# A change to a kernel

A Trainium2 kernel in raw Bass. Each change is traced through the code before it is run; then its result is given, and at the end why.

## The inputs

The reference program's inputs, by name, type and shape:

~~~text
L0_attn_x: float32 [2, 2048, 256]
L0_attn_Wq: float32 [256, 256]
L0_attn_bq: float32 [256]
L0_attn_Wk: float32 [256, 256]
L0_attn_bk: float32 [256]
L0_attn_Wv: float32 [256, 256]
L0_attn_bv: float32 [256]
L0_attn_Wo: float32 [256, 256]
L0_attn_bo: float32 [256]
L0_ffn_w1: float32 [8, 256, 128]
L0_ffn_b1: float32 [8, 128]
L0_ffn_w2: float32 [8, 128, 256]
L0_ffn_b2: float32 [8, 256]
L0_ffn_centroids: float32 [8, 256]
L0_ffn_w_route: float32 [8, 256]
L0_c: float32 [2, 256]
L0_wmod: float32 [256, 1536]
~~~

## The kernel

This version passes the check below. Parts that the changes do not touch are left out, as marked.

~~~python
import math
import concourse.bass as bass
from concourse import mybir
from contextlib import ExitStack
F32 = mybir.dt.float32
F32R = mybir.dt.float32r
ALU = mybir.AluOpType
ACT = mybir.ActivationFunctionType
AXX = mybir.AxisListType.X
P = 128
LN_EPS = 1e-5
DEN_EPS = 1e-6
NORM_EPS2 = 1e-24
GATE_MIN = 0.25
class Unit:
    def __init__(self, it, h, n_units, per_batch):
        self.it, self.h, self.n_units, self.per_batch = it, h, n_units, per_batch
    def plus(self, d):
        k = self.h + d
        return Unit(self.it + k // 2 if k // 2 else self.it, k % 2, self.n_units, self.per_batch)
    def __bool__(self):
        return not isinstance(self.it, int) or 0 <= 2 * self.it + self.h < self.n_units
    def nth(self, i):
        return isinstance(self.it, int) and 2 * self.it + self.h == i
    def count(self, n=1, c=0):
        return self.it * (2 * n) + (self.h * n + c)
    def tile(self, t):
        return self.it * 4 + (2 * self.h + t)
    def batch(self):
        return self.it // (self.per_batch // 2)
def wait(eng, sem, value):
# ... lines 32 to 40 stand in the diff
    NE, _, HID = w1.shape
    NC = E // P
    NT = S // P
    NU = NT // 2
    UPB = NU // B
# ... lines 46 to 50 left out
    with ctx:
        def sb(name, shape, dt=F32):
            return ctx.enter_context(nc.sbuf_tensor(name, shape, dt))
        def sem(name):
            return ctx.enter_context(nc.semaphore(name))
        def unit(u):
            return Unit(u // 2, u % 2, NU, UPB)
        def pipeline(eng, step, start, loop_from, loop_to, stop=NU):
            for u in range(start, loop_from):
                step(unit(u))
            with eng.Fori(loop_from // 2, loop_to // 2) as it:
                for h in range(2):
                    step(Unit(it, h, NU, UPB))
            for u in range(loop_to, stop):
                step(unit(u))
        x_sb = sb("x_sb", [P, NT, E])
        q_sb = sb("q_sb", [P, NT, E])
        ident = sb("ident", [P, P])
        ones_r = sb("ones_r", [P, P], F32R)
        ones_f = ones_r[:, :].bitcast(F32)
# ... lines 71 to 73 left out
        c_sb = sb("c_sb", [P, NC, B])
        c_exp = sb("c_exp", [P, NC, B])
        c_den = sb("c_den", [P, NC, B])
        c_rec = sb("c_rec", [P, NC, B])
        c_silu = sb("c_silu", [P, NC, B])
        early = sb("early", [P, NC * 6 * E])
        wmod_sb = early[:, :].rearrange("p (c n) -> p c n", c=NC)
        qz, m_f = (early[:, i * 2 * E:(i + 1) * 2 * E].rearrange("p (t e) -> p t e", t=2) for i in range(2))
        kv_b = early[:, 4 * E:4 * E + P].rearrange("p (c n) -> p c n", c=NC)
# ... lines 83 to 89 stand in the diff
        n_qkv = NC * 3 * E
        wqkv_hi, wqkv_lo = (setup_r[:, i * n_qkv:(i + 1) * n_qkv].rearrange("p (c n) -> p c n", c=NC) for i in range(2))
        wqkv_raw = q_sb[:, 0:NC * 3, :].rearrange("p (c k) e -> p c (k e)", c=NC)
        m_hi = sb("m_hi", [P, B, NC, E], F32R)
        m_lo = sb("m_lo", [P, B, NC, E], F32R)
        qz_hi = sb("qz_hi", [P, NC, E], F32R)
        qz_lo = sb("qz_lo", [P, NC, E], F32R)
# ... lines 97 to 116 stand in the diff
        w_hi = sb("w_hi", [P, 2 * NE, E], F32R)
        w_lo = sb("w_lo", [P, 2 * NE, E], F32R)
        w1_hi, w1_lo = (m[:, 0:NE, :].rearrange("p (c g) (k j) -> p c (g k) j", c=NC, k=E // HID)
                        for m in (w_hi, w_lo))
        w2_hi, w2_lo = (m[:, NE:2 * NE, :] for m in (w_hi, w_lo))
        b2_r = sb("b2_r", [P, E], F32R)
        route_r = sb("route_r", [P, NC, 4 * NE], F32R)
# ... lines 124 to 133 left out
        tr_f = sb("tr_f", [P, 2, NC, 2 * P])
        tr_hi = sb("tr_hi", [P, 2, NC, 2 * P], F32R)
        tr_lo = sb("tr_lo", [P, 2, NC, 2 * P], F32R)
# ... lines 137 to 153 left out
        g_second = sb("g_second", [P, 2])
        g_nat = sb("g_nat", [P, 2, 4 * NE])
        gT_f = sb("gT_f", [4 * NE, 2, 2 * P])
# ... lines 157 to 166 stand in the diff
        d_wo = sem("d_wo"); d_w = sem("d_w"); d_small = sem("d_small")
# ... lines 168 to 183 stand in the diff
        a_qk = sem("a_qk"); a_v = sem("a_v"); a_exp = sem("a_exp"); a_vs = sem("a_vs"); a_neg = sem("a_neg")
        a_fm = sem("a_fm"); a_kst = sem("a_kst"); a_kv = sem("a_kv"); a_acc = sem("a_acc")
        f_ksum = sem("f_ksum"); f_ksrow = sem("f_ksrow"); f_step = sem("f_step"); f_kvm = sem("f_kvm")
        f_m = sem("f_m"); f_m_read = sem("f_m_read"); f_ready = sem("f_ready")
        o_prod = sem("o_prod"); o_den = sem("o_den"); o_z = sem("o_z"); o_qz = sem("o_qz"); o_tp = sem("o_tp")
        o_hi = sem("o_hi"); o_lo = sem("o_lo"); o_y = sem("o_y"); o_x1 = sem("o_x1")
        e_st = sem("e_st"); e_stats = sem("e_stats"); e_eps = sem("e_eps"); e_pow = sem("e_pow")
# ... lines 191 to 197 stand in the diff
        e_hhi = sem("e_hhi"); e_hlo = sem("e_hlo"); e_hlo_v = sem("e_hlo_v")
        e_f2 = sem("e_f2"); e_yg = sem("e_yg"); e_y = sem("e_y")
        last_f2 = sem("last_f2"); last_scaled = sem("last_scaled"); last_y = sem("last_y")
        met_v = sem("met_v"); met_g = sem("met_g"); met_s = sem("met_s")
        def wait_alone(eng, met, on, value):
            wait(eng, on, value)
            if not isinstance(value, int):
                eng.sem_inc(met, 1)
        def lo_made(u, p):
            if p < 0:
                u, p = u.plus(-1), p + NP
            if u.nth(NU - 1) or u.nth(NU - 2):
# ... lines 210 to 216 stand in the diff
            return columns[:, b:b + 1] if isinstance(b, int) else columns[:, bass.ds(b, 1)]
        wmod_chunks = wmod.rearrange("(c p) n -> p c n", p=P)
        block = ctx.enter_context(nc.Block())
        @block.sync
        def _(sp):
            def load_x(it, h):
                t = it * 4 + 2 * h
                wait(sp, x_in[h], it * 16)
# ... lines 225 to 245 stand in the diff
            def store(u):
                wait(sp, e_y, u.count(1, 1))
                sp.dma_start(out_tiles[:, bass.ds(u.tile(0), 2), :],
                             x_sb[:, bass.ds(u.tile(0), 2), :]).then_inc(y_out[u.h], 16)
            def put_gates(u):
                wait(sp, e_gT, u.count(1, 1))
                sp.dma_start(g_dram[u.h, :, :], gT_f[0:NE, u.h, :]).then_inc(g_put, 16)
            def spread_gates(u, p):
                if p == 0:
                    wait(sp, g_put, u.count(16, 16))
                wait(sp, e_mul, u.count(NP, p + 1 - NP))
# ... lines 257 to 269 left out
            for t in range(2):
                sp.wait_ge(last_y, t + 1)
                sp.dma_start(out_tiles[:, NT - 2 + t, :], x_sb[:, NT - 2 + t, :]).then_inc(y_out[1], 16)
            sp.wait_ge(y_out[0], 16 * (NU // 2))
            sp.wait_ge(y_out[1], 16 * (NU // 2 + 1))
        @block.gpsimd
        def _(pool):
            gp = nc.gpsimd
            gp.memset(ident[:, :], 0.0).then_inc(const_step, 1)
            gp.memset(head_mask[:, :], 1.0).then_inc(const_step, 1)
# ... lines 280 to 291 left out
            gp.memset(k_sum[:, :, :], 0.0).then_inc(a_kst, 1)
            def make_rstd(u, eps, power, done):
                h = u.h
                gp.tensor_scalar(neg_mean[:, h, :], mv[:, h, :, 0], -1.0, None, ALU.mult)
                gp.tensor_scalar(var_eps[:, h, :], mv[:, h, :, 1], LN_EPS, None, ALU.add).then_inc(eps, 1)
                wait(pool, eps, u.count(1, 1))
                gp.tensor_tensor(rstd[:, h, :], var_eps[:, h, :], minus_half[:, 0:2], ALU.pow).then_inc(power, 1)
                wait(pool, power, u.count(1, 1))
                gp.tensor_tensor(neg_mr[:, h, :], neg_mean[:, h, :], rstd[:, h, :], ALU.mult).then_inc(done, 1)
# ... lines 301 to 304 left out
            def split_lo(u):
                h = u.h
                wait(pool, a_hi, u.count(1, 1))
                wait(pool, a_v, u.count(1, -1))
                gp.tensor_tensor(tr_lo[:, h, :, :], tr_f[:, h, :, :], tr_hi[:, h, :, :].bitcast(F32), ALU.subtract)\
                  .then_inc(a_lo, 1)
            def add_ksum(u):
                b = u.batch()
                for t in range(2):
                    wait(pool, a_fm, u.count(2, t + 1))
                    wait_alone(pool, met_g, a_kst, u.count(2, t + 1))
                    add = gp.tensor_tensor(k_sum[:, b, :], k_sum[:, b, :], k_sb[:, u.h, t, :], ALU.add)
                    add.then_inc(a_kst, 1)
# ... lines 318 to 324 stand in the diff
                    rstd_a(u.plus(2))
                if u.plus(1):
                    split_lo(u.plus(1))
# ... lines 328 to 340 stand in the diff
                if u.nth(5):
                    pool.wait_ge(f_ksrow, B)
                wait_alone(pool, met_g, o_z, u.count(1, 0))
                q4 = q_sb[:, bass.ds(u.tile(0), 2), :].rearrange("p t (h d) -> p t h d", d=D)
                ks = of_batch(ksum_row, u.batch()).rearrange("p o (h d) -> p o h d", d=D).to_broadcast([P, 2, NH, D])
                gp.tensor_tensor(prod[:, :, 0:D].rearrange("p (t h) d -> p t h d", t=2), q4, ks, ALU.mult)\
                  .then_inc(o_prod, 1)
            def make_qz(u):
# ... lines 349 to 353 left out
                gp.tensor_tensor(n4, q4, z4, ALU.mult).then_inc(o_qz, 1)
# ... lines 355 to 360 left out
            def norm_e(u):
                wait(pool, e_lgn, u.count(1, -1))
                wait_alone(pool, met_g, e_sq, u.count(2, 2))
                gp.tensor_scalar(h_n2[:, u.h, :], h_n2[:, u.h, :], NORM_EPS2, None, ALU.max).then_inc(e_n2, 1)
# ... lines 365 to 367 left out
            def lo_e(u, p):
# ... lines 369 to 372 left out
                gp.tensor_tensor(hid_lo[:, p, :, :], hid_g[:, p % 2, :, :], hid_hi[:, p, :, :].bitcast(F32),
                                 ALU.subtract).then_inc(e_hlo, 1)
            def exp_gates(u):
                wait(pool, e_top, u.count(1, 1))
                gp.tensor_tensor(second_by[:, :], top[:, :, 1], top[:, :, 0], ALU.subtract).then_inc(e_shift, 1)
                wait(pool, e_shift, u.count(1, 1))
                gp.tensor_tensor(g_second[:, :], euler[:, :], second_by[:, :], ALU.pow).then_inc(e_gexp, 1)
            def add_experts(u):
                wait_alone(pool, met_g, e_yg, u.count(1, 1))
                xt = x_sb[:, bass.ds(u.tile(0), 2), :]
                gp.tensor_tensor(xt, xt, y_g[:, :, :], ALU.add).then_inc(e_y, 1)
            def lo_gates(u):
# ... lines 385 to 391 left out
                gp.tensor_tensor(gT_r[32:32 + NE, u.h, :], gT_f[0:NE, u.h, :], gT_r[0:NE, u.h, :].bitcast(F32),
                                 ALU.subtract).then_inc(e_gTr, 1)
            def step_e(u):
# ... lines 395 to 417 left out
                if u.nth(-1):
                    for j in (3, 2, 1):
                        add_bo(unit(NU - j))
            def normalise_centroids():
# ... lines 422 to 429 stand in the diff
            step_a(unit(NU - 2))
            make_qz(u0)
            make_prod(unit(1))
            make_qz(unit(1))
            step_a(unit(NU - 1))
            rstd_e(u0)
# ... lines 436 to 442 left out
            pipeline(gp, step_e, -1, 2, NU - 6)
        @block.scalar
        def _(act):
            ac = nc.scalar
# ... lines 447 to 455 stand in the diff
                for t in range(2):
                    last = ac.activation(nat[:, u.h, t, :], x_sb[:, u.tile(t), :], ACT.Identity,
                                         bias=neg_mr[:, u.h, t:t + 1], scale=rstd[:, u.h, t:t + 1])
                last.then_inc(a_xn, 1)
            def modulate(u, b):
                wait(act, a_tp, u.count(1, 1))
                wait(act, a_lo, u.count(1, -1))
# ... lines 463 to 467 left out
            def negative_part(u, t):
                wait(act, a_qk, u.count(2, t + 1))
                ac.activation(e_sb[:, t, :], bank[2 + t][:, :], ACT.Relu, scale=-1.0).then_inc(a_neg, 1)
            def exp_qk(u, t):
                wait(act, a_neg, u.count(2, t + 1))
                ac.activation(e_sb[:, t, :], e_sb[:, t, :], ACT.Exp, scale=-1.0).then_inc(a_exp, 1)
# ... lines 474 to 478 left out
            def step_a(u):
                negative_part(u, 0)
                if u.plus(1):
                    modulate(u.plus(1), u.plus(1).batch())
                exp_qk(u, 0)
                negative_part(u, 1)
                exp_qk(u, 1)
                if u.plus(2):
                    normalise(u.plus(2))
                if not u.nth(NU - 1):
# ... lines 489 to 494 stand in the diff
            def hi_o(u):
                wait(act, o_tp, u.count(1, 1))
                wait(act, o_y, u.count(1, 0))
                ac.activation(qz_hi[:, :, :].rearrange("p c n -> p (c n)"), bank[0][:, :], ACT.Copy).then_inc(o_hi, 1)
# ... lines 499 to 519 left out
            def keep_gates(u):
                wait(act, e_gT, u.count(1, 1))
                wait(act, e_f2, u.count(NP, 1 - 2 * NP))
                ac.activation(gT_r[0:NE, u.h, :], gT_f[0:NE, u.h, :], ACT.Copy).then_inc(e_gThi, 1)
                ac.activation(gT_r[64:64 + NE, u.h, :], gT_f[0:NE, u.h, :], ACT.Copy).then_inc(e_gThi2, 1)
# ... lines 525 to 531 left out
            def hi_hid(u, p):
                wait(act, e_mul, u.count(NP, p + 1))
                wait(act, e_f2, u.count(NP, p + 1 - NP))
                ac.activation(hid_hi[:, p, :, :].rearrange("p j n -> p (j n)"),
                              hid_g[:, p % 2, :, :].rearrange("p j n -> p (j n)"), ACT.Copy).then_inc(e_hhi, 1)
# ... lines 537 to 570 left out
        def _(pe):
            te = nc.tensor
# ... lines 573 to 591 left out
            def qk(u, t):
                h = u.h
                if t == 0:
                    wait(pe, a_lo, u.count(1, 1))
                tok = slice(t * P, (t + 1) * P)
                wait(pe, a_fm, u.count(2, t - 1))
                te.matmul(bank[2 + t][:, :], ones_r[:, :], bqk_r[:, :], start=True, stop=False)
                for c in range(NC):
                    last = mm3(bank[2 + t][:, :], tr_hi[:, h, c, tok], tr_lo[:, h, c, tok],
                               wqkv_hi[:, c, 0:2 * E], wqkv_lo[:, c, 0:2 * E], False, c == NC - 1)
                last.then_inc(a_qk, 1)
# ... lines 603 to 610 stand in the diff
                    tok = slice(t * P, (t + 1) * P)
                    for c in range(NC):
                        last = mm3(bank[4 + h][:, t * E:(t + 1) * E], tr_hi[:, h, c, tok], tr_lo[:, h, c, tok],
                                   wqkv_hi[:, c, 2 * E:3 * E], wqkv_lo[:, c, 2 * E:3 * E], c == 0, c == NC - 1)
                last.then_inc(a_v, 1)
            def kv(u):
                h = u.h
                wait(pe, a_fm, u.count(2, 2))
# ... lines 619 to 625 stand in the diff
                            f = slice(c * P + half, c * P + half + 64)
                            last = te.matmul(kv_bank(u)[half:half + 64, c * 64:(c + 1) * 64], v_sb[:, h, t, f],
                                             k_sb[:, h, t, f], start=(t == 0), stop=(t == 1))
                last.then_inc(a_kv, 1)
            def step_a(u):
                qk(u, 0)
                if u.plus(1):
                    tp_a(u.plus(1))
                qk(u, 1)
                v(u)
                if u.plus(-1):
# ... lines 637 to 643 stand in the diff
                                     c_silu[:, c, :], start=(c == 0), stop=(c == NC - 1))
# ... lines 645 to 663 stand in the diff
            mod_rows(1)
            pe.wait_ge(cent_sq_ready, 1)
            for c in range(NC):
                last = te.matmul(bank[5][:, 0:NE], ones_f, cent_sq[:, c, :], start=(c == 0), stop=(c == NC - 1))
            last.then_inc(cent_done, 1)
            pipeline(te, step_a, 1, 2, NU - 4, NU - 3)
            def sum_k(b, to):
                pe.wait_ge(a_kst, 2 * UPB * (b + 1) + 1)
                te.matmul(to, ones_f, k_sum[:, b, :], start=True, stop=True).then_inc(f_ksum, 1)
# ... lines 673 to 688 left out
            def attend(u):
                b = u.batch()
                wait(pe, o_lo, u.count(1, 1))
                for t in range(2):
                    tok = slice(t * P, (t + 1) * P)
                    to = bank[0][:, t * E:(t + 1) * E]
# ... lines 695 to 702 left out
                transposes(nat[:, u.h, :, :], bank[0]).then_inc(e_tp, 1)
            def route(u):
# ... lines 705 to 716 stand in the diff
                wait(pe, e_mul, u.count(NP, p + 1 - NP))
                if u.nth(0) and p == 0:
                    pe.wait_ge(a_acc, NU + 1)
                if u.nth(0) and p == 2:
                    pe.wait_ge(f_m_read, B)
                for j in range(2):
                    e = 2 * p + j
                    to = bank[2 + p][:, 2 * P * j:2 * P * (j + 1)]
# ... lines 725 to 728 left out
            def second(u, p):
                wait(pe, *lo_made(u, p))
                if u.nth(0) and p == 0:
                    pe.wait_ge(f_ready, B)
                    pe.wait_ge(b2_ready, 1)
# ... lines 734 to 740 stand in the diff
                    if p == 0:
                        te.matmul(to, gT_r[:, u.h, tok], b2_r[:, :], start=(t == 0 or u.nth(NU - 1)), stop=False, skip_group_check=True)
                    for j in range(2):
                        e = 2 * p + j
                        last = mm3(to, hid_hi[:, p, j, tok], hid_lo[:, p, j, tok], w2_hi[:, e, :],
# ... lines 746 to 810 left out
        def _(dve):
            ve = nc.vector
            TT = ve.tensor_tensor
            for rows in (bqk_r[:, :], b2_r[:, :], gT_r[:, :, :], g_nat[:, :, :]):
                last = ve.memset(rows.bitcast(F32), 0.0)
            last.then_inc(zero_rows, 1)
            ve.memset(ones_r[:, :].bitcast(F32), 1.0).then_inc(ones_ready, 1)
            ve.memset(kv_acc[:, :, :, :], 0.0).then_inc(a_acc, 1)
            def stats_of(u, x_ready, st, done, pooled):
# ... lines 820 to 825 left out
                wait_alone(dve, met_v, st, u.count(1, 1))
# ... lines 827 to 829 left out
            def stats_a(u):
                stats_of(u, lambda: dve.wait_ge(x_in[u.h], (u.it + 1) * 16), a_st, a_stats, a_rstd)
            u0 = unit(0)
            stats_a(u0)
            dve.wait_ge(c_exp_ready, 1)
            ve.tensor_scalar(c_den[:, :, :], c_exp[:, :, :], 1.0, None, ALU.add).then_inc(silu_step, 1)
# ... lines 836 to 851 stand in the diff
            ve.tensor_scalar(mod_col[:, 2:4, :], mc[:, 2:4, :], 1.0, None, ALU.add).then_inc(modcol_ready, 1)
            def split_a(u):
# ... lines 854 to 856 left out
                ve.tensor_copy(tr_hi[:, h, :, :], tr_f[:, h, :, :]).then_inc(a_hi, 1)
            for c in range(NC):
                dve.wait_ge(qkv_step, c + 1)
# ... lines 860 to 878 stand in the diff
            def split_route():
                n = 2 * NE
                dve.wait_ge(cent_ready, 1)
                TT(route_raw[:, :, 0:NE], route_raw[:, :, 0:NE],
                   cent_rn[:, :].rearrange("p (o e) -> p o e", o=1).to_broadcast([P, NC, NE]), ALU.mult)\
                    .then_inc(route_step, 1)
                dve.wait_ge(route_step, 1)
                ve.tensor_copy(route_r[:, :, 0:n], route_raw).then_inc(route_step, 1)
# ... lines 887 to 919 stand in the diff
                if t == 0:
                    wait(dve, a_kv, u.count(1, -1))
                    wait(dve, a_kst, u.count(2, -1))
                ve.scalar_tensor_tensor(q_sb[:, u.tile(t), :], bank[2 + t][:, 0:E], 1.0, e_sb[:, t, 0:E],
                                        ALU.add, ALU.max)
                ve.scalar_tensor_tensor(k_sb[:, h, t, :], bank[2 + t][:, E:2 * E], 1.0, e_sb[:, t, E:2 * E],
                                        ALU.add, ALU.max).then_inc(a_fm, 1)
            def add_kv(u):
# ... lines 928 to 931 left out
                TT(acc, acc, kv_bank(u)[:, 0:P], ALU.add).then_inc(a_acc, 1)
            def split_weights(u):
                i = u.count(1, 0)
                if isinstance(i, int):
                    dve.wait_ge(d_w, 48)
                src = w_raw[:, bass.ds(i, 1), :]
                hi = w_hi[:, bass.ds(i, 1), :]
                ve.tensor_copy(hi, src).then_inc(w_hi_done, 1)
                wait(dve, w_hi_done, u.count(1, 1))
                TT(w_lo[:, bass.ds(i, 1), :], src, hi.bitcast(F32), ALU.subtract).then_inc(w_ready, 1)
            def step_a(u):
                if u.plus(-2):
                    add_kv(u.plus(-2))
                if not u.nth(0) and not u.nth(1):
                    split_weights(u)
                if u.plus(1):
# ... lines 948 to 970 stand in the diff
                dve.wait_ge(f_ksrow, b + 1)
                dve.wait_ge(a_acc, UPB * (b + 1) + 1)
                wait(dve, f_m, b)
                for c in range(NC):
                    for half in HALVES:
                        rows = slice(half, half + 64)
# ... lines 977 to 981 left out
                for half in HALVES:
                    rows = slice(half, half + 64)
# ... lines 984 to 996 left out
            def denominators(u):
                wait(dve, o_prod, u.count(1, 1))
                wait(dve, o_qz, u.count(1, 0))
                ve.tensor_reduce(den[:, :, :].rearrange("p t h -> p (t h)"), prod, axis=AXX, op=ALU.add).then_inc(o_den, 1)
                wait(dve, o_den, u.count(1, 1))
                ve.reciprocal(z[:, :, :], den[:, :, :]).then_inc(o_z, 1)
            def lo_o(u):
                wait(dve, o_hi, u.count(1, 1))
                TT(qz_lo[:, :, :].rearrange("p c n -> p (c n)"), bank[0][:, :],
                   qz_hi[:, :, :].rearrange("p c n -> p (c n)").bitcast(F32), ALU.subtract).then_inc(o_lo, 1)
            def add_attention(u):
                wait(dve, o_y, u.count(1, 1))
                if u.nth(0):
                    dve.wait_ge(a_bo, NU - 4)
                if u.nth(NU - 4):
                    dve.wait_ge(a_bo, NU)
                xt = x_sb[:, bass.ds(u.tile(0), 2), :]
                TT(xt, xt, bank[0][:, :].rearrange("p (t e) -> p t e", t=2), ALU.add).then_inc(o_x1, 1)
            def stats_e(u):
                def x_ready():
                    if u.nth(0):
                        dve.wait_ge(a_rstd, NU)
                    wait_alone(dve, met_v, o_x1, u.count(1, 1))
                stats_of(u, x_ready, e_st, e_stats, e_rstd)
            def modulate_e(u):
# ... lines 1022 to 1026 left out
                shift_b, cb = (of_batch(mod_row[:, :, k, :], b).to_broadcast([P, 2, E]) for k in (1, 2))
                TT(xn, xn, cb, ALU.mult).then_inc(e_xc, 1)
# ... lines 1029 to 1031 left out
                TT(nat[:, h, :, :], xn, shift_b, ALU.add).then_inc(e_h, 1)
            def lo_e(u):
                h = u.h
                wait(dve, e_hi, u.count(1, 1))
                TT(tr_lo[:, h, :, :].rearrange("p c n -> p (c n)"), bank[0][:, :],
                   tr_hi[:, h, :, :].rearrange("p c n -> p (c n)").bitcast(F32), ALU.subtract).then_inc(e_lo, 1)
            def gate(u, p):
# ... lines 1039 to 1042 left out
                TT(hid_g[:, s, :, :].rearrange("p j n -> p (j n)"), bank[2 + p][:, :],
                   g_bc[:, p, :, :].rearrange("p j n -> p (j n)"), ALU.mult).then_inc(e_mul, 1)
            def lo_hid(u, p):
                wait(dve, e_hhi, u.count(NP, p + 1))
                wait(dve, e_f2, u.count(NP, p + 1 - NP))
                TT(hid_lo[:, p, :, :], hid_g[:, p % 2, :, :], hid_hi[:, p, :, :].bitcast(F32), ALU.subtract)\
                    .then_inc(e_hlo_v, 1)
# ... lines 1050 to 1063 stand in the diff
                wait(dve, e_top, u.count(1, 1))
                TT(first_of[:, :, :], logit, top[:, :, 0:1].to_broadcast([P, 2, NE]), ALU.is_ge)
                TT(second_of, logit, top[:, :, 1:2].to_broadcast([P, 2, NE]), ALU.is_ge).then_inc(e_gstep, 1)
            def gates_b(u):
                wait(dve, e_gstep, u.count(G, 1))
# ... lines 1069 to 1072 left out
                last.then_inc(e_gstep, 1)
                wait(dve, e_gstep, u.count(G, 2))
                ve.tensor_reduce(g_sum[:, :], g_sel, axis=AXX, op=ALU.add).then_inc(e_gstep, 1)
                wait(dve, e_gstep, u.count(G, 3))
                ve.reciprocal(g_rec[:, :], g_sum[:, :]).then_inc(e_gstep, 1)
                wait(dve, e_gstep, u.count(G, 4))
                rec = g_rec[:, :].rearrange("p (t o) -> p t o", o=1).to_broadcast([P, 2, NE])
                TT(g_nat[:, :, 0:NE], g_sel, rec, ALU.mult).then_inc(e_gnat, 1)
# ... lines 1081 to 1083 left out
                wait(dve, e_gnat, u.count(1, 1))
                for q in range(4):
                    to = gT_f[:, u.h, :].rearrange("k (t q j) -> k t q j", t=2, q=4)[:, :, q, :]
                    last = ve.transpose(to, g_nat[32 * q:32 * (q + 1), :, :])
                last.then_inc(e_gT, 1)
            def scale_experts(u):
                b = u.batch()
                wait(dve, e_f2, u.count(NP, NP))
                wait(dve, e_y, u.count(1, 0))
                TT(y_g, bank[6][:, :].rearrange("p (t e) -> p t e", t=2),
                   of_batch(mod_row[:, :, 3, :], b).to_broadcast([P, 2, E]), ALU.mult).then_inc(e_yg, 1)
            def at_end(u):
                return u.nth(NU - 1) or u.nth(NU - 2)
            def step_e(u):
# ... lines 1098 to 1113 left out
                if at_end(u):
                    lo_hid(u, 1)
                if u.plus(2):
                    modulate_e(u.plus(2))
                if u.plus(3):
# ... lines 1119 to 1129 stand in the diff
                if u:
                    gate(u, 3)
                if at_end(u):
# ... lines 1133 to 1138 stand in the diff
            split_m(0, bank[1])
            step_a(unit(NU - 2))
            denominators(u0)
            lo_o(u0)
# ... lines 1143 to 1160 left out
            for t in range(2):
                dve.wait_ge(last_f2, t + 1)
                TT(y_g[:, t, :], sums(unit(NU - 1), t), mod_row[:, B - 1, 3, :], ALU.mult).then_inc(last_scaled, 1)
                dve.wait_ge(last_scaled, t + 1)
                xt = x_sb[:, NT - 2 + t, :]
                TT(xt, xt, y_g[:, t, :], ALU.add).then_inc(last_y, 1)
def kernel(**inputs):
# ... lines 1168 to 1171 left out
    B, S, E = a["attn_x"].shape
# ... lines 1173 to 1195 left out
~~~

## The check

Each version is built for the chip and then run in the instruction-level simulator with its race detector on. The run must end, and the outputs must be finite and agree with the reference within bounds. A version can fail by a data race, a semaphore race, a deadlock, NaN or inf, wrong values, a read of memory that it has not written, or a refusal by the build. The simulator fills memory that was never written with NaN and refuses most reads of bytes that still belong to an earlier tile. The race detector takes semaphore waits and drains, with what follows from them, as order. Queue order serves between TensorE's matmuls and transposes, except in the row-tile case below; on another engine it does not order a compute instruction's write after an earlier compute instruction's read, whatever the distance. It also counts as data races, when nothing orders them, two engines on one PSUM bank and 32-partition quadrant, reads included; two matmuls from different row tiles of one tiling mode into one bank and quadrant; and two Pool instructions in which different Q7 cores both read or both write the same 16 partitions, the cores being counted from each operand's start partition. A wait on an engine's compute instruction covers its earlier compute instructions. Most reads of SBUF or PSUM bytes last written under another tensor's name are refused, padding included.

## Change 1, to the kernel above

~~~diff
--- before.py
+++ after.py
@@ -32,9 +32,8 @@
     if isinstance(value, int) and value <= 0:
         return
     eng.wait_ge(sem, value)
-MODROW_STEPS = 4
 HALVES = (0, 64)
-N_SMALL = 4
+N_SMALL = 5
 def adaln_block(nc, x, wqkvT, rows, cols, woT, w1, w2, b2, cT, wmod, out):
     S, E = x.shape
     B = cT.shape[1]
@@ -83,7 +82,7 @@
         kv_m = early[:, 5 * E:6 * E].rearrange("p (c n) -> p c n", c=NC)
         prod = early[:, 6 * E:6 * E + 2 * NH * (D + 1)].rearrange("p (k d) -> p k d", d=D + 1)
         mod_col = sb("mod_col", [P, 4, B])
-        mod_row = sb("mod_row", [P, B, 4, E])
+        mod_row = sb("mod_row", [P, B, 5, E])
         hid_pair = sb("hid_pair", [P, 2, NP * 4 * P], F32R)
         hid_hi, hid_lo = (hid_pair[:, i, :].rearrange("p (s j n) -> p s j n", s=NP, j=2) for i in range(2))
         setup_r = hid_pair[:, :, :].rearrange("p i n -> p (i n)")
@@ -97,20 +96,19 @@
         hid_g = sb("hid_g", [P, 2, 2, 2 * P])
         g_bc = sb("g_bc", [P, NP, 2, 2 * P])
         setup_f = g_bc[:, :, :, :].rearrange("p s j n -> p (s j n)")
-        rows_raw, b2_raw = setup_f[0:33, 0:3 * E], setup_f[0:2 * NE, 3 * E:4 * E]
-        bqk_raw, bo_raw = rows_raw[:, 0:2 * E], rows_raw[:, 2 * E:3 * E]
-        c_rep = setup_f[:, 4 * E:6 * E].rearrange("p (c b n) -> p c b n", c=NC, b=B)
+        bqk_raw, bo_raw = setup_f[0:33, 0:2 * E], setup_f[0:B, 2 * E:3 * E]
+        b2_raw = setup_f[0:NE, 3 * E:4 * E]
+        mod_of = setup_f[0:B, 4 * E:8 * E].rearrange("b (k e) -> b k e", k=4)
+        ga_bo = hid_g[0:B, 0, 0, :]
         bqk_t = setup_r[0:33, 2 * n_qkv:2 * n_qkv + 2 * E]
         b2_t = setup_r[0:NE, 2 * n_qkv + 2 * E:2 * n_qkv + 3 * E]
-        gate_sign, gate_abs, gate_size = ([q_sb[:, 8 + 2 * k + i, :] for i in range(2)] for k in range(3))
-        bo_sb = q_sb[:, 14, :]
+        gate_sign, gate_abs, gate_size = (q_sb[0:B, 8 + 2 * k:10 + 2 * k, :] for k in range(3))
         bqk_r = sb("bqk_r", [P, 2 * E], F32R)
         cols_sb = sb("cols_sb", [P, NC * 2 * NE + NC + NE])
         route_raw = cols_sb[:, 0:NC * 2 * NE].rearrange("p (c n) -> p c n", c=NC)
         bv_sb = cols_sb[:, NC * 2 * NE:NC * 2 * NE + NC]
         b1_sb = cols_sb[:, NC * 2 * NE + NC:]
         wo_sb = sb("wo_sb", [P, NC, E])
-        ga_bo = sb("ga_bo", [P, B, E])
         w_raw = q_sb[:, NT - 2 * NE:NT, :]
         w1_raw = w_raw[:, 0:NE, :].rearrange("p (c g) (k j) -> p c (g k) j", c=NC, k=E // HID)
         w2_raw = w_raw[:, NE:2 * NE, :]
@@ -157,10 +155,12 @@
         gT_r = sb("gT_r", [P, 2, 2 * P], F32R)
         bank = [ctx.enter_context(nc.psum_tensor(f"bank{i}", [P, 512], F32)) for i in range(8)]
         chunks = "p (c n) -> p c n"
+        mod_dram = nc.dram_tensor("mod_dram", (B, 5, E), F32, kind="Internal").ap()
         g_dram = nc.dram_tensor("g_dram", (2, NE, 2 * P), F32, kind="Internal").ap()
         xn = bank[7][:, :].rearrange("p (t e) -> p t e", t=2)
-        lg = bank[1][:, 0:8 * NE].rearrange("p (t k) -> p t k", t=2)
-        scratch = bank[1][:, 2 * P:]
+        lgT = bank[1][0:4 * NE, 0:2 * P]
+        lg = bank[1][:, 2 * P:2 * P + 8 * NE].rearrange("p (t k) -> p t k", t=2)
+        scratch = bank[1][:, 2 * P + 8 * NE:]
         logit, second_of, g_sel = (
             scratch[:, 2 * i * NE:2 * (i + 1) * NE].rearrange("p (t e) -> p t e", t=2) for i in range(3))
         d_c = sem("d_c"); d_wmod = [sem(f"d_wmod{k}") for k in range(3)]; d_qkv = sem("d_qkv")
@@ -168,16 +168,17 @@
         x_in = [sem(f"x_in{h}") for h in range(2)]
         y_out = [sem(f"y_out{h}") for h in range(2)]
         const_step = sem("const_step"); const_ready = sem("const_ready")
-        c_exp_ready = sem("c_exp_ready"); silu_step = sem("silu_step"); c_rep_ready = sem("c_rep_ready")
+        c_exp_ready = sem("c_exp_ready"); silu_step = sem("silu_step"); silu_ready = sem("silu_ready")
         modcol_done = sem("modcol_done"); modcol_ready = sem("modcol_ready")
-        modrow_done = sem("modrow_done"); modrow_step = sem("modrow_step")
+        modrow_done = sem("modrow_done"); modrow_step = sem("modrow_step"); modrow_ready = sem("modrow_ready")
+        mod_put = sem("mod_put"); mod_got = sem("mod_got")
         qkv_step = sem("qkv_step"); qkv_ready = sem("qkv_ready")
         zero_rows = sem("zero_rows"); ones_ready = sem("ones_ready")
         cent_done = sem("cent_done"); cent_n2_ready = sem("cent_n2_ready"); cent_ready = sem("cent_ready")
         cent_sq_ready = sem("cent_sq_ready"); route_step = sem("route_step"); route_ready = sem("route_ready")
         b2_split = sem("b2_split"); b2_ready = sem("b2_ready")
         w_hi_done = sem("w_hi_done"); w_ready = sem("w_ready")
-        bo_ready = sem("bo_ready"); bo_done = sem("bo_done"); ga_bo_ready = sem("ga_bo_ready"); a_bo = sem("a_bo")
+        a_bo = sem("a_bo")
         bqk_step = sem("bqk_step"); bqk_ready = sem("bqk_ready")
         a_st = sem("a_st"); a_eps = sem("a_eps"); a_stats = sem("a_stats"); a_pow = sem("a_pow"); a_rstd = sem("a_rstd")
         a_xn = sem("a_xn"); a_tp = sem("a_tp"); a_hf = sem("a_hf"); a_hi = sem("a_hi"); a_lo = sem("a_lo")
@@ -191,7 +192,7 @@
         e_rstd = sem("e_rstd"); e_xn = sem("e_xn"); e_xc = sem("e_xc")
         e_h = sem("e_h"); e_sq = sem("e_sq"); e_n2 = sem("e_n2"); e_rn = sem("e_rn")
         e_tp = sem("e_tp"); e_hi = sem("e_hi"); e_lo = sem("e_lo")
-        e_route = sem("e_route"); e_lgn = sem("e_lgn"); e_gstep = sem("e_gstep"); e_cos = sem("e_cos"); e_gnat = sem("e_gnat")
+        e_route = sem("e_route"); e_lgn = sem("e_lgn"); e_gstep = sem("e_gstep"); e_cos = sem("e_cos"); e_logit = sem("e_logit"); e_gnat = sem("e_gnat")
         e_top = sem("e_top"); e_shift = sem("e_shift"); e_gexp = sem("e_gexp"); e_gT = sem("e_gT"); e_gThi = sem("e_gThi"); e_gThi2 = sem("e_gThi2"); e_gTr = sem("e_gTr")
         g_put = sem("g_put"); g_got = [sem(f"g_got{p}") for p in range(NP)]
         e_f1 = sem("e_f1"); e_gelu = sem("e_gelu"); e_mul = sem("e_mul")
@@ -210,7 +211,7 @@
                 return e_hlo_v, u.count(NP, p + 1) - NP * (NU - 2)
             return e_hlo, u.count(NP, p + 1)
         def sums(u, t):
-            return bank[7][:, 0:E] if t == 1 and u.nth(NU - 1) else bank[6][:, t * E:(t + 1) * E]
+            return bank[7 * t][:, 0:E] if u.nth(NU - 1) else bank[6][:, t * E:(t + 1) * E]
         def kv_bank(u):
             return bank[2] if u.nth(NU - 1) else bank[6 + u.h]
         def of_batch(columns, b):
@@ -225,21 +226,26 @@
                 sp.dma_start(x_sb[:, bass.ds(t, 2), :], x_tiles[:, bass.ds(t, 2), :]).then_inc(x_in[h], 16)
             x_tiles = x.rearrange("(t p) e -> p t e", p=P)
             out_tiles = out.rearrange("(t p) e -> p t e", p=P)
-            small = [(rows_raw[0:1, :], rows), (rows_raw[32:33, :], rows), (cols_sb[:, :], cols),
-                     (b2_raw[:, :], b2)]
-            assert len(small) == N_SMALL
+            def load_wmod(k):
+                cols_k = slice(k * 2 * E, (k + 1) * 2 * E)
+                sp.dma_start(wmod_sb[:, :, cols_k], wmod_chunks[:, :, cols_k]).then_inc(d_wmod[k], 16)
             load_x(0, 0)
-            sp.dma_start(wmod_sb[:, :, 0:2 * E], wmod_chunks[:, :, 0:2 * E]).then_inc(d_wmod[0], 16)
+            load_wmod(0)
             sp.dma_start(wqkv_raw[:, :, :], wqkvT.rearrange("(c p) n -> p c n", p=P)).then_inc(d_qkv, 16)
             load_x(0, 1)
-            for to, of in small:
-                sp.dma_start(to, of).then_inc(d_small, 16)
+            load_wmod(1)
+            load_wmod(2)
             load_x(1, 0)
             load_x(1, 1)
             sp.dma_start(w1_raw[:, 0, :, :], w1[:, 0:P, :].rearrange("e p j -> p e j")).then_inc(d_w, 16)
             sp.dma_start(w1_raw[:, 1, :, :], w1[:, P:2 * P, :].rearrange("e p j -> p e j")).then_inc(d_w, 16)
             sp.dma_start(w2_raw, w2.rearrange("e p d -> p e d")).then_inc(d_w, 16)
             sp.dma_start(wo_sb[:, :, :], woT.rearrange("(c p) n -> p c n", p=P)).then_inc(d_wo, 16)
+            sp.wait_ge(modrow_ready, 1)
+            sp.dma_start(mod_dram[:, 0:4, :], mod_of).then_inc(mod_put, 16)
+            sp.dma_start(mod_dram[:, 4, :], ga_bo).then_inc(mod_put, 16)
+            sp.wait_ge(mod_put, 32)
+            sp.dma_start(mod_row[:, :, :, :], mod_dram.partition_broadcast(P)).then_inc(mod_got, 16)
             with sp.Fori(2, NU // 2) as it:
                 for h in range(2):
                     load_x(it, h)
@@ -318,7 +324,7 @@
             def add_bo(u):
                 wait_alone(pool, met_g, a_xn, u.count(1, 1))
                 xt = x_sb[:, bass.ds(u.tile(0), 2), :]
-                gp.tensor_tensor(xt, xt, ga_bo[:, bass.ds(u.batch(), 1), :].to_broadcast([P, 2, E]), ALU.add)\
+                gp.tensor_tensor(xt, xt, of_batch(mod_row[:, :, 4, :], u.batch()).to_broadcast([P, 2, E]), ALU.add)\
                   .then_inc(a_bo, 1)
             def step_a(u):
                 if u.plus(2):
@@ -328,13 +334,24 @@
                 if u.plus(-1):
                     add_ksum(u.plus(-1))
                 if u.nth(2):
-                    pool.wait_ge(ga_bo_ready, B)
+                    pool.wait_ge(mod_got, 16)
                 if u.plus(-2) and not u.plus(-2).nth(NU - 4) and not u.plus(-2).nth(NU - 3):
                     add_bo(u.plus(-2))
+            def split_bqk():
+                pool.wait_ge(d_small, 16 * N_SMALL)
+                pool.wait_ge(zero_rows, 1)
+                pool.wait_ge(a_rstd, 1)
+                gp.tensor_copy(bqk_t[32:33, :], bqk_raw[32:33, :]).then_inc(bqk_step, 1)
+                pool.wait_ge(bqk_step, 1)
+                gp.tensor_copy(bqk_r[0:1, :], bqk_raw[0:1, :]).then_inc(bqk_step, 1)
+                pool.wait_ge(bqk_step, 2)
+                gp.tensor_tensor(bqk_r[32:33, :], bqk_raw[32:33, :], bqk_t[32:33, :].bitcast(F32), ALU.subtract)\
+                  .then_inc(bqk_ready, 1)
+                pool.wait_ge(bqk_ready, 1)
             u0 = unit(0)
             rstd_a(u0)
+            split_bqk()
             rstd_a(u0.plus(1))
-            split_lo(u0)
             def make_prod(u):
                 if u.nth(0):
                     pool.wait_ge(f_ksrow, 1)
@@ -422,8 +439,10 @@
                 pool.wait_ge(cent_n2_ready, 1)
                 gp.tensor_tensor(cent_rn[:, :], cent_n2[:, :], minus_half[:, :], ALU.pow).then_inc(cent_ready, 1)
             step_a(u0)
+            step_a(unit(1))
+            step_a(unit(2))
             normalise_centroids()
-            pipeline(gp, step_a, 1, 2, NU - 4, NU - 2)
+            pipeline(gp, step_a, 3, 4, NU - 4, NU - 2)
             pool.wait_ge(f_ksrow, 1)
             gp.memset(prod[:, :, D:D + 1], DEN_EPS)
             make_prod(u0)
@@ -447,9 +466,11 @@
             act.dma_start(c_sb[:, :, :], cT.rearrange("(c p) b -> p c b", p=P)).then_inc(d_c, 16)
             act.wait_ge(d_c, 16)
             ac.activation(c_exp[:, :, :], c_sb[:, :, :], ACT.Exp, scale=-1.0).then_inc(c_exp_ready, 1)
-            for k in range(1, 3):
-                cols_k = slice(k * 2 * E, (k + 1) * 2 * E)
-                act.dma_start(wmod_sb[:, :, cols_k], wmod_chunks[:, :, cols_k]).then_inc(d_wmod[k], 16)
+            small = [(bqk_raw[0:1, :], rows[:, 0:2 * E]), (bqk_raw[32:33, :], rows[:, 0:2 * E]),
+                     (bo_raw, rows[0, 2 * E:3 * E].partition_broadcast(B)), (cols_sb[:, :], cols), (b2_raw, b2[0:NE, :])]
+            assert len(small) == N_SMALL
+            for to, of in small:
+                act.dma_start(to, of).then_inc(d_small, 16)
             def normalise(u):
                 wait(act, a_rstd, u.count(1, 1))
                 wait(act, a_tp, u.count(1, -1))
@@ -489,6 +510,9 @@
                     keep_v(u)
             u0 = unit(0)
             normalise(u0)
+            act.wait_ge(d_qkv, 16)
+            for c in range(NC):
+                ac.activation(wqkv_hi[:, c, :], wqkv_raw[:, c, :], ACT.Copy).then_inc(qkv_step, 1)
             act.wait_ge(modcol_ready, 1)
             modulate(u0, 0)
             normalise(u0.plus(1))
@@ -603,8 +627,6 @@
             def v(u):
                 h = u.h
                 wait(pe, a_vs, u.count(1, -1))
-                if u.nth(0):
-                    pe.wait_ge(bo_ready, 1)
                 if u.nth(1):
                     pe.wait_ge(cent_n2_ready, 1)
                 for t in range(2):
@@ -619,7 +641,7 @@
                 wait(pe, a_vs, u.count(1, 1))
                 wait(pe, a_acc, u.count(1, 0))
                 if u.nth(0):
-                    pe.wait_ge(modrow_step, MODROW_STEPS * B)
+                    pe.wait_ge(modrow_ready, 1)
                 for c in range(NC):
                     for t in range(2):
                         for half in HALVES:
@@ -637,7 +659,7 @@
                     kv(u.plus(-1))
             u0 = unit(0)
             pe.wait_ge(d_wmod[0], 16)
-            pe.wait_ge(c_rep_ready, 1)
+            pe.wait_ge(silu_ready, 1)
             for k in range(4):
                 for c in range(NC):
                     last = te.matmul(bank[5][:, k * B:(k + 1) * B], wmod_sb[:, c, k * P:(k + 1) * P],
@@ -645,19 +667,14 @@
             last.then_inc(modcol_done, 1)
             pe.wait_ge(const_ready, 1)
             tp_a(u0)
-            def mod_rows(b):
-                wait(pe, modrow_step, MODROW_STEPS * b)
-                for k in range(2):
-                    pe.wait_ge(d_wmod[1 + k], 16)
-                    for c in range(NC):
-                        last = te.matmul(bank[6 + k][:, :], c_rep[:, c, b, :],
-                                         wmod_sb[:, c, 2 * E * (k + 1):2 * E * (k + 2)],
-                                         start=(c == 0), stop=(c == NC - 1))
+            def mod_rows(k):
+                pe.wait_ge(d_wmod[1 + k], 16)
+                for c in range(NC):
+                    last = te.matmul(bank[6 + k][0:B, :], c_silu[:, c, :], wmod_sb[:, c, 2 * E * (k + 1):2 * E * (k + 2)],
+                                     start=(c == 0), stop=(c == NC - 1))
                 last.then_inc(modrow_done, 1)
             mod_rows(0)
-            pe.wait_ge(d_small, 16 * N_SMALL)
             pe.wait_ge(ones_ready, 1)
-            te.matmul(bank[4][:, 0:E], ones_f[0:1, :], bo_raw[0:1, :], start=True, stop=True).then_inc(bo_done, 1)
             pe.wait_ge(qkv_ready, 1)
             pe.wait_ge(bqk_ready, 1)
             step_a(u0)
@@ -705,12 +722,10 @@
                 h = u.h
                 wait(pe, e_lo, u.count(1, 1))
                 wait(pe, e_lgn, u.count(1, 0))
-                for t in range(2):
-                    tok = slice(t * P, (t + 1) * P)
-                    for c in range(NC):
-                        te.matmul(lg[:, t, :], tr_hi[:, h, c, tok], route_r[:, c, :], start=(c == 0), stop=False)
-                        last = te.matmul(lg[:, t, 0:2 * NE], tr_lo[:, h, c, tok], route_r[:, c, 0:2 * NE],
-                                         start=False, stop=(c == NC - 1))
+                for c in range(NC):
+                    for k, part in enumerate((tr_hi, tr_lo)):
+                        last = te.matmul(lgT, route_r[:, c, :], part[:, h, c, :],
+                                         start=(c == 0 and k == 0), stop=(c == NC - 1 and k == 1))
                 last.then_inc(e_route, 1)
             def first(u, p):
                 h = u.h
@@ -734,7 +749,8 @@
                 if p == 0:
                     wait(pe, e_gTr, u.count(1, 1))
                     wait(pe, e_gThi2, u.count(1, 1))
-                    wait(pe, e_yg, u.count(1, 0))
+                    if not u.nth(NU - 1):
+                        wait(pe, e_yg, u.count(1, 0))
                 for t in range(2):
                     tok = slice(t * P, (t + 1) * P)
                     to = sums(u, t)
@@ -836,16 +852,8 @@
             dve.wait_ge(silu_step, 1)
             ve.reciprocal(c_rec[:, :, :], c_den[:, :, :]).then_inc(silu_step, 1)
             dve.wait_ge(silu_step, 2)
-            TT(c_silu[:, :, :], c_sb[:, :, :], c_rec[:, :, :], ALU.mult).then_inc(silu_step, 1)
-            dve.wait_ge(silu_step, 3)
-            for c in range(NC):
-                last = ve.tensor_copy(c_rep[:, c, :, :],
-                                      c_silu[:, c, :].rearrange("p (b o) -> p b o", o=1).to_broadcast([P, B, P]))
-            last.then_inc(c_rep_ready, 1)
+            TT(c_silu[:, :, :], c_sb[:, :, :], c_rec[:, :, :], ALU.mult).then_inc(silu_ready, 1)
             stats_a(u0.plus(1))
-            dve.wait_ge(d_qkv, 16)
-            for c in range(NC):
-                ve.tensor_copy(wqkv_hi[:, c, :], wqkv_raw[:, c, :]).then_inc(qkv_step, 1)
             dve.wait_ge(modcol_done, 1)
             mc = bank[5][:, 0:4 * B].rearrange("p (k b) -> p k b", b=B)
             ve.tensor_copy(mod_col[:, 0:2, :], mc[:, 0:2, :])
@@ -860,19 +868,16 @@
                 last = TT(wqkv_lo[:, c, :], wqkv_raw[:, c, :], wqkv_hi[:, c, :].bitcast(F32), ALU.subtract)
             last.then_inc(qkv_ready, 1)
             split_a(u0)
+            dve.wait_ge(a_hi, 1)
+            TT(tr_lo[:, 0, :, :], tr_f[:, 0, :, :], tr_hi[:, 0, :, :].bitcast(F32), ALU.subtract).then_inc(a_lo, 1)
             dve.wait_ge(d_small, 16 * N_SMALL)
-            dve.wait_ge(zero_rows, 1)
-            ve.tensor_copy(bqk_t[32:33, :], bqk_raw[32:33, :]).then_inc(bqk_step, 1)
-            ve.tensor_copy(bqk_r[0:1, :], bqk_raw[0:1, :])
-            dve.wait_ge(bqk_step, 1)
-            TT(bqk_r[32:33, :], bqk_raw[32:33, :], bqk_t[32:33, :].bitcast(F32), ALU.subtract).then_inc(bqk_ready, 1)
             TT(cent_sq[:, :, :], route_raw[:, :, 0:NE], route_raw[:, :, 0:NE], ALU.mult).then_inc(cent_sq_ready, 1)
             def split_b2():
-                ve.tensor_copy(b2_r[0:NE, :], b2_raw[0:NE, :])
-                ve.tensor_copy(b2_r[32:32 + NE, :], b2_raw[0:NE, :])
-                ve.tensor_copy(b2_t, b2_raw[0:NE, :]).then_inc(b2_split, 1)
+                ve.tensor_copy(b2_r[0:NE, :], b2_raw)
+                ve.tensor_copy(b2_r[32:32 + NE, :], b2_raw)
+                ve.tensor_copy(b2_t, b2_raw).then_inc(b2_split, 1)
                 dve.wait_ge(b2_split, 1)
-                TT(b2_r[64:64 + NE, :], b2_raw[0:NE, :], b2_t.bitcast(F32), ALU.subtract).then_inc(b2_ready, 1)
+                TT(b2_r[64:64 + NE, :], b2_raw, b2_t.bitcast(F32), ALU.subtract).then_inc(b2_ready, 1)
             def clip_centroids():
                 dve.wait_ge(cent_done, 1)
                 ve.tensor_scalar(cent_n2[:, :], bank[5][:, 0:NE], NORM_EPS2, None, ALU.max).then_inc(cent_n2_ready, 1)
@@ -887,33 +892,27 @@
                 dve.wait_ge(route_step, 2)
                 TT(route_r[:, :, n:2 * n], route_raw, route_r[:, :, 0:n].bitcast(F32), ALU.subtract)\
                     .then_inc(route_ready, 1)
-            def mod_rows(b):
-                dve.wait_ge(modrow_done, b + 1)
-                ga, shift_b = (bank[6][:, k * E:(k + 1) * E] for k in range(2))
-                cb, gb = (bank[7][:, k * E:(k + 1) * E] for k in range(2))
-                ve.tensor_copy(mod_row[:, b, 1, :], shift_b)
-                ve.tensor_scalar(mod_row[:, b, 2, :], cb, 1.0, None, ALU.add)
+            def mod_rows():
+                dve.wait_ge(modrow_done, 2)
+                ga, shift_b = (bank[6][0:B, k * E:(k + 1) * E] for k in range(2))
+                cb, gb = (bank[7][0:B, k * E:(k + 1) * E] for k in range(2))
+                ve.tensor_copy(mod_of[:, 1, :], shift_b)
+                ve.tensor_scalar(mod_of[:, 2, :], cb, 1.0, None, ALU.add)
                 both = ((0, ga), (1, gb))
                 for i, src in both:
-                    last = ve.tensor_scalar(gate_sign[i], src, 0.0, 2.0, ALU.is_ge, ALU.mult)
+                    last = ve.tensor_scalar(gate_sign[:, i, :], src, 0.0, 2.0, ALU.is_ge, ALU.mult)
                 last.then_inc(modrow_step, 1)
-                dve.wait_ge(modrow_step, MODROW_STEPS * b + 1)
+                dve.wait_ge(modrow_step, 1)
                 for i, src in both:
-                    last = ve.scalar_tensor_tensor(gate_abs[i], gate_sign[i], -1.0, src, ALU.add, ALU.mult)
+                    last = ve.scalar_tensor_tensor(gate_abs[:, i, :], gate_sign[:, i, :], -1.0, src, ALU.add, ALU.mult)
                 last.then_inc(modrow_step, 1)
-                dve.wait_ge(modrow_step, MODROW_STEPS * b + 2)
-                for i, src in both:
-                    last = ve.tensor_scalar(gate_size[i], gate_abs[i], GATE_MIN, None, ALU.max)
-                last.then_inc(modrow_step, 1)
-                dve.wait_ge(modrow_step, MODROW_STEPS * b + 3)
-                for i, src in both:
-                    last = ve.scalar_tensor_tensor(mod_row[:, b, 3 * i, :], gate_sign[i], -1.0, gate_size[i],
-                                                   ALU.add, ALU.mult)
-                last.then_inc(modrow_step, 1)
-            def bias_o(b):
-                dve.wait_ge(bo_ready, 1)
-                dve.wait_ge(modrow_step, MODROW_STEPS * (b + 1))
-                TT(ga_bo[:, b, :], bo_sb, mod_row[:, b, 0, :], ALU.mult).then_inc(ga_bo_ready, 1)
+                dve.wait_ge(modrow_step, 2)
+                ve.tensor_scalar(gate_size, gate_abs, GATE_MIN, None, ALU.max).then_inc(modrow_step, 1)
+                dve.wait_ge(modrow_step, 3)
+                ve.scalar_tensor_tensor(mod_of[:, 0:4:3, :], gate_sign, -1.0, gate_size, ALU.add, ALU.mult)\
+                  .then_inc(modrow_step, 1)
+                dve.wait_ge(modrow_step, 4)
+                TT(ga_bo, bo_raw, mod_of[:, 0, :], ALU.mult).then_inc(modrow_ready, 1)
             def feature_map(u, t):
                 h = u.h
                 wait(dve, a_exp, u.count(2, t + 1))
@@ -948,23 +947,18 @@
                     split_a(u.plus(1))
                 feature_map(u, 0)
                 feature_map(u, 1)
-                for b in range(B):
-                    if u.nth(b):
-                        split_weights(u)
-                        bias_o(b)
-                if u.nth(1):
+                if u.nth(0) or u.nth(1):
+                    split_weights(u)
+                if u.nth(3):
                     split_b2()
                     split_route()
                 if u.plus(3):
                     stats_a(u.plus(3))
             stats_a(unit(2))
-            dve.wait_ge(bo_done, 1)
-            ve.tensor_copy(bo_sb, bank[4][:, 0:E]).then_inc(bo_ready, 1)
-            mod_rows(0)
             step_a(u0)
-            mod_rows(1)
+            mod_rows()
             clip_centroids()
-            pipeline(ve, step_a, 1, 2, NU - 4, NU - 3)
+            pipeline(ve, step_a, 1, 4, NU - 4, NU - 3)
             def mask_kv(b, sums):
                 dve.wait_ge(f_ksum, b + 1)
                 ve.tensor_copy(ksum_row[:, b, :], sums).then_inc(f_ksrow, 1)
@@ -1050,14 +1044,19 @@
             G = 4
             def gates_a(u):
                 wait(dve, e_route, u.count(1, 1))
+                by_quarter = lgT.rearrange("k (t q j) -> k t q j", t=2, q=4)
+                for q in range(4):
+                    last = ve.transpose(lg[32 * q:32 * (q + 1), :, :], by_quarter[:, :, q, :])
+                last.then_inc(e_lgn, 1)
+                wait(dve, e_lgn, u.count(1, 1))
                 wait(dve, e_rn, u.count(1, 1))
                 cos = lg.rearrange("p t (k j e) -> p t k j e", k=2, j=2)[:, :, :, 0, :]
                 TT(cos, cos, h_rn[:, u.h, :].rearrange("p (t k e) -> p t k e", k=1, e=1).to_broadcast([P, 2, 2, NE]),
                    ALU.mult).then_inc(e_cos, 1)
                 wait(dve, e_cos, u.count(1, 1))
                 ve.tensor_reduce(logit, lg.rearrange("p t (k e) -> p t e k", e=NE), axis=AXX, op=ALU.add)\
-                  .then_inc(e_lgn, 1)
-                wait_alone(dve, met_v, e_lgn, u.count(1, 1))
+                  .then_inc(e_logit, 1)
+                wait_alone(dve, met_v, e_logit, u.count(1, 1))
                 for t in range(2):
                     last = ve.max(top[:, t, :], logit[:, t, :])
                 last.then_inc(e_top, 1)
@@ -1119,11 +1118,13 @@
                     add_attention(u.plus(3))
                 if u.nth(-1):
                     split_m(1, bank[4])
+                if at_end(u):
+                    scale_experts(u.plus(-1))
                 if u:
                     gate(u, 2)
                 if at_end(u):
                     lo_hid(u, 2)
-                if u.plus(-1):
+                elif u.plus(-1):
                     scale_experts(u.plus(-1))
                 if u.plus(3):
                     stats_e(u.plus(3))
@@ -1133,6 +1134,7 @@
                     lo_hid(u, 3)
                 if u.plus(2):
                     lo_e(u.plus(2))
+            dve.wait_ge(mod_got, 16)
             ve.memset(kv_m[:, :, :], 0.0)
             mask_kv(0, bank[0][:, 0:E])
             step_a(unit(NU - 3))
~~~

### Trace

1. Hunks in order.
 - `N_SMALL` becomes 5 and `MODROW_STEPS` goes.
 - `mod_row` grows to [P,B,5,E] and tensor `ga_bo` goes. `mod_of`, `bo_raw` and `b2_raw` are views of `g_bc`; `ga_bo` is a view of `hid_g`; the gate temporaries are `q_sb[0:B, 8:14]`.
 - `mod_dram` is new. Bank 1 is re-cut into `lgT`, `lg` and scratch.
 - New semaphores are `silu_ready`, `modrow_ready`, `mod_put`, `mod_got`, `e_logit`; four go.
 - `sums` uses banks 0 and 7 for the last unit.
 - SP loads all of wmod and bounces the rows through DRAM. ACT issues the small loads and makes `wqkv_hi`.
 - Pool splits bqk, moves `normalise_centroids` and reads row 4 in `add_bo`.
 - PE changes `mod_rows`, `route` and the `e_yg` wait.
 - DVE changes `mod_rows`, `tr_lo` of unit 0, the position of `split_b2`/`split_route`, the transposes in `gates_a`, and the place of `scale_experts`.

2. Sizes. The bank views imply 2E = 512, so E = 256, NC = 2. Four pairs give NE = 8, and the batch code gives B = 2. Sixteen weight tiles split one per unit give NU = 16, NT = 32. `g_bc` holds 4·2·256 = 2048 = 8E floats, so `mod_of` at 4E:8E ends exactly at the edge. `ga_bo` is 256 floats. `mod_row` grows by 2 KiB and the old `ga_bo` frees 2 KiB. Bank 1 uses 256 + 64 + 48 = 368 of 512 columns. Everything fits.

3. Do the bounced rows reach DRAM complete? DVE ends with `TT(ga_bo, bo_raw, mod_of[:, 0, :], ...)` incrementing `modrow_ready`, which covers its earlier writes. SP waits for it, issues two stores on `mod_put`, waits 32 (both full counts), then issues the broadcast. The Trainium skill's DMA page says that only the full count means landed data, and 32 is the full count of two. Shapes are [B,4,E], [B,E] and [P,B,5,E].

4. Who reads `mod_row`? Pool's `add_bo(0)` comes in step 2, after `pool.wait_ge(mod_got, 16)`. `nth(2)` needs an integer `it`; `step_a(unit(2))` is now called statically, so the wait is emitted. DVE waits `mod_got` before `mask_kv`.

5. Deadlock around SP? SP holds units 4 and up until `modrow_ready`. DVE's `mod_rows` follows `step_a(u0)`, whose `stats_a(3)` needs, of SP's loads, only `load_x(1, 1)`, issued earlier. PE gives `modrow_done` 2 after its `step_a(u0)`, which needs `qkv_ready` (ACT copies, then DVE) and `bqk_ready` (Pool, on `d_small` 80 and `zero_rows`). `stats_a(4)` is in DVE step 1, after `mod_rows`. No cycle.

6. Centroids: `clip_centroids` waits `cent_done`, issued after PE's `mod_rows(1)`. Pool reaches `normalise_centroids` after steps 0 to 2, which need DVE up to step 2 (`split_a(3)` for `split_lo(3)`). DVE asks for `cent_ready` only at `u.nth(3)`, after `split_a(4)` and with loop start 4, so step 3 is static. That closes too.

7. `a_lo` now has two producers. DVE increments it for unit 0; Pool's first increment is `split_lo(1)`, after `a_hi` ≥ 2. The second `a_hi` comes from DVE's `split_a(1)`, behind the `tr_lo` instruction, and a wait covers earlier ones. No mixed count.

8. Bias split on Pool: each of the three instructions is separated by its own semaphore wait, with `a_rstd` before and `bqk_ready` after, so no two Q7 cores overlap. DVE lost its `zero_rows` wait, though `split_b2` overwrites memset rows. The chain Pool `zero_rows` → `bqk_ready` → PE `a_qk` → ACT → `a_exp` → DVE precedes step 3.

9. PE lost its `d_small` wait, and `bv_sb`/`b1_sb` readers might lean on it. PE still waits `bqk_ready`, which Pool raises after `d_small` 80.

10. `wqkv_raw`: ACT waits `d_qkv` and DVE inherits it through `qkv_step`. `feature_map` overwriting tiles 0 and 1 comes after `a_exp`, behind PE's `qkv_ready`, so ACT's reads are over.

11. Modulation rows: PE writes banks 6 and 7 on partitions 0:2, DVE reads only after `modrow_done` 2, and `kv(0)` waits `modrow_ready`. Each dependent DVE step waits 1, 2, 3, 4. `mod_of[:, 0:4:3, :]` gives rows 0 and 3, matching [B,2,E]; each instruction has at most one PSUM tensor input. Tiles 8 to 13 are rewritten at units 4 to 6, after the waited reads.

12. Aliases: spreading gates into `g_bc` follows `mod_put` on SP itself. `gate` writing `hid_g` follows DVE's `mod_got`, which follows `mod_put`. Lines using `hid_g` in setup are not visible, if any exist.

13. Routing: `matmul(lgT, route_r[:, c, :], part[:, h, c, :])` gives [32,256]. Four matmuls form one group, start only on the first. The transpose for q maps token 128t + 32q + j to partition 32q + j, column k, the inverse of the gT pattern. The additional lo·lo term is tiny. Output is fp32 PSUM, a legal VectorE write.

14. `e_lgn` now rises before the cosine and the reduce. Can `route(u+1)` collide in bank 1 with DVE? `route` also waits `e_lo`. The old code had scratch in bank 1 read by `gates_b` after `e_lgn`, so `e_lgn` never covered it; the remaining cover is `e_lo(u+1)`, with `lo_e(u.plus(2))` last in the DVE step. Where `gates_a` stands in the step is left out, but it precedes `gates_b`.

15. The same early rise affects `norm_e(u)`, formerly held behind the cosine of u-2 reading `h_rn`. `e_sq` of u descends from `e_h` of u, in DVE step u-2 after `lo_e(u-1)` of step u-3; by step 14 the gates of u-2 precede that. Covered, subject to those hidden lines.

16. Last unit: t = 0 writes bank 0, t = 1 bank 7, both with start set. Bank 0's last readers are ACT's hi and DVE's `lo_e(15)`, and `route(15)` waited `e_lo`. Bank 6 is no longer touched, so dropping `e_yg` is consistent. Moving `scale_experts(u-1)` before `gate(u, 2)` waits on `second(u-1, 3)`, which needs gates of u-1 only; PE's exact order is hidden, and `first(u, 2)` itself needs only `gate(u-1, 2)`. At unit 15, its hid_lo was made by DVE in the previous step. `elif` keeps one call per step.

17. Weighing: no printed line gives a fault. The riskiest new access is PE writing `lgT` into bank 1 after the earlier `e_lgn`, closed by `wait(pe, e_lo, u.count(1, 1))` together with DVE order. Residual doubt lies in the hidden step order and in the builder's acceptance of a PSUM-to-PSUM transpose. The forecast is a pass.

Verdict before the run: it passes the check (chance of passing: 77 in 100).

### Result

The version passed the check. It also gave the right result on a Trainium2 chip.

## Why change 1 passed

A near version failed with a data race:

~~~text
RaceCondition: Serialization hazard (Pool instruction with Q7 core 2 reading SBUF partitions 32-47 then Pool instruction with Q7 core 0 reading SBUF partitions 32-47): the earlier instruction is Pool instruction #17 and engine Pool is only synchronized with Pool instructions through #16 when the current instruction issues; two Q7 cores both reading, or both writing, the same 16 SBUF partitions at the same time can corrupt data and hang the Pool engine (seen on trn2 hardware). Make the Pool engine wait for the earlier instruction's completion before it issues the current one.
Earlier instruction:
[cut]
~~~

From that version to this one:

~~~diff
--- before.py
+++ after.py
@@ -341,4 +341,5 @@
                 pool.wait_ge(d_small, 16 * N_SMALL)
                 pool.wait_ge(zero_rows, 1)
+                pool.wait_ge(a_rstd, 1)
                 gp.tensor_copy(bqk_t[32:33, :], bqk_raw[32:33, :]).then_inc(bqk_step, 1)
                 pool.wait_ge(bqk_step, 1)
~~~

The easiest place to break was the new `split_bqk()` on Pool, called right after `rstd_a(u0)`. The last instruction of `make_rstd`, `gp.tensor_tensor(neg_mr[:, h, :], neg_mean[:, h, :], rstd[:, h, :], ALU.mult)`, has operands that start at partition 0, so Q7 core 2 reads partitions 32-47. The next compute instruction reads `bqk_raw[32:33, :]`. Cores are counted from the operand's start partition, so core 0 reads there.

`wait(pool, power, ...)` covers the pow and what came before it, not the multiply. In this version `pool.wait_ge(a_rstd, 1)` also covers the multiply. The near version lacks exactly that line. Its message fits: core 2, then core 0, on 32-47, with Pool synchronized through #16 and the earlier instruction #17. The printed part of the message does not name the pair; likely #16 is the pow and #17 the multiply. The other two waits of the near version, `d_small` and `zero_rows`, say nothing about Pool's own work.

Inside the block `bqk_step` 1 and 2 separate the three instructions, and `pool.wait_ge(bqk_ready, 1)` guards `rstd_a(u0.plus(1))`. The deciding rule comes from the message and the check: two Q7 cores must not both read the same 16 partitions unwaited. The Trainium skill's GPSIMD page adds that consecutive Pool instructions are no barrier between cores.

The trace in hindsight. The forecast was right. Step 8 decided it: it named `a_rstd` before the block, `bqk_ready` after it and the waits between, though it did not name the partitions or cores. Step 17 ranked `lgT` in bank 1 as the riskiest access; the near version's run shows that the Pool wait carried real danger.

One step is false. Step 16 says `second(u-1, 3)` "needs gates of u-1 only"; it waits `lo_made`, so also the hi/lo split, and it queues behind p = 0, which waits `e_gTr`, `e_gThi2` and, except for the last unit, `e_yg`. The conclusion survives.

Steps 12, 14, 15 and 16 rested on left-out lines. The pass settles, for the check, their order and the build's acceptance of the PSUM-to-PSUM transpose; the chip run gave the right result.

To carry over. When setup work on partitions 32 and up is moved onto Pool, find the Pool instructions before it and after it, count the Q7 cores from each operand's start partition, and where different cores both read or both write the same 16 partitions, require between the two instructions an explicit drain or a wait that covers the earlier one, not a wait that covers only an earlier step.
